# A change to a kernel

A Trainium2 kernel in raw Bass. Each change is traced through the code before it is run; then its result is given, and at the end why.

## The inputs

From the reference program:

~~~python
kernel_name = 'mk_vit_tower_postln_d2_tok_img768_r4_7edb49'
~~~

The reference program's inputs, by name, type and shape:

~~~text
x: float32 [64, 224, 224, 3]
L0_tok_W: float32 [192, 768]
L0_tok_b: float32 [192]
L0_tok_cls_token: float32 [1, 1, 192]
L0_tok_pos_embed: float32 [1, 197, 192]
L0_attn_W_qkv: float32 [192, 576]
L0_attn_b_qkv: float32 [576]
L0_attn_W_out: float32 [192, 192]
L0_attn_b_out: float32 [192]
L0_ffn_Wg: float32 [192, 4]
L0_ffn_bg: float32 [4]
L0_ffn_W1: float32 [4, 192, 768]
L0_ffn_b1: float32 [4, 768]
L0_ffn_W2: float32 [4, 768, 192]
L0_ffn_b2: float32 [4, 192]
L1_attn_sc_token: float32 [1, 196, 192]
L1_attn_W_qkv: float32 [192, 576]
L1_attn_W_proj: float32 [192, 192]
L1_attn_b_proj: float32 [192]
L1_ffn_w1: float32 [192, 768]
L1_ffn_b1: float32 [768]
L1_ffn_w2: float32 [768, 192]
L1_ffn_b2: float32 [192]
L1_ffn_router_w: float32 [192, 3]
L1_ffn_router_b: float32 [3]
L1_ffn_w_down: float32 [3, 192, 8]
L1_ffn_w_up: float32 [3, 8, 192]
~~~

## The kernel

This version passes the check below. Parts that the changes do not touch are left out, as marked.

~~~python
import concourse.bass as bass
from concourse import mybir
from contextlib import ExitStack
F32 = mybir.dt.float32
F16 = mybir.dt.float16
U32 = mybir.dt.uint32
I32 = mybir.dt.int32
ALU = mybir.AluOpType
ACT = mybir.ActivationFunctionType
AX = mybir.AxisListType
P = 128
E = 192
# ... lines 13 to 22 left out
CT = 3
CHUNK = CT * P
EPS = 1e-5
# ... lines 26 to 39 left out
        ins = nc.tensor.matmul(out, l, r, start=first and n == 0, stop=last and n == len(pairs) - 1)
# ... lines 41 to 51 left out
def setup(nc, loads_all, consts_d, masks, ident, ident16, sem, sb, sums, scratch, fill_d, tokens):
# ... lines 53 to 58 left out
    with nc.Block() as block:
# ... lines 60 to 89 left out
        def _(dve):
# ... lines 91 to 98 left out
            nc.vector.tensor_tensor(addend[:, :, :], pos[:, :, :], tokb[:, :, :], ALU.add)
# ... lines 100 to 121 left out
def attention(nc, layer, NB, src_d, dst_d, W, masks, ident, ident16, places, order, sem, sb, pb):
# ... lines 123 to 125 left out
    kcol = lambda g: slice(NG * P + P * g, NG * P + P * g + P)
    vcol, ocol = slice(2 * NG * P, 2 * NG * P + E), slice(2 * NG * P + E, 2 * NG * P + 2 * E)
    scale = float(E) ** -0.5 if L0 else float(HD) ** -0.5
    qtiles = token_tiles(NT)
    NKEYS = NT if L0 else NT + NSC
    NTE = NT + 1
    U = 3 if L0 else 6
    BG = U // NG
    SETS = 2 * BG
    GT = NG * NT
    n_ = lambda s: f"a{layer}_{s}"
    xtok = [sb(n_(f"xtok{i}"), [P, 2, 256 if not L0 else E], F32) for i in range(2)]
    xsp = sb(n_("xsp"), [P, 2, 2 * E], F16)
    xs = [sb(n_(f"xs{i}"), [P, 3, NTE], F16) for i in range(2)]
    xres = [sb(n_(f"xres{i}"), [P, 2, E], F32) for i in range(2)]
    patches = [sb(n_(f"patch{i}"), [P, KD, NT], F32) for i in range(2)] if L0 else None
    ones2 = sb(n_("ones2"), [P, P], F16) if L0 else None
    ph = sb(n_("ph"), [P, KD, NT], F16) if L0 else None
    pl = sb(n_("pl"), [P, KD, NT], F16) if L0 else None
    kq = [sb(n_(f"kq{i}"), [P, 4, GT], F16) for i in range(2)]
    vaug = [sb(n_(f"v{i}"), [P, 2, HEADS, 32], F32) for i in range(2)]
    nmax = sb(n_("nmax"), [P, 2, NG * P], F16)
    probs = [[sb(n_(f"p{i}{kt}"), [P, HG, NT], F32) for kt in range(2)] for i in range(SETS)]
    osb = [sb(n_(f"o{i}"), [P, NG, NT], F32) for i in range(2)]
    rsum = sb(n_("rsum"), [P, 2, HEADS], F32)
    otok = sb(n_("otok"), [P, 2, E], F32)
    osp = sb(n_("osp"), [P, 2, 2 * E], F16)
    os = sb(n_("os"), [P, 3, NTE], F16)
# ... lines 154 to 162 stand in the diff
    place = None if L0 else [sb(n_(f"place{i}"), [P, 2], U32) for i in range(2)]
    if not L0:
        sctok = sb(n_("sctok"), [P, 2, E], F32)
        kqs = sb(n_("kqs"), [P, 2, GT], F16)
        vs = sb(n_("vs"), [P, 2, HEADS, 32], F32)
    FB = 4
    S = pb(n_("S"), [P, HG, 512], F32)
    F = pb(n_("F"), [P, FB, 512], F32)
    K1, K2, Q1, Q2 = range(4)
    projected = [(which, g) for g in range(NG) for which in "KQ"] if L0 else [("K", 0), ("K", 1), ("Q", 0), ("Q", 1),
                                                                             ("K", 2), ("Q", 2)]
    KQW = 1 if L0 else 2
    def part(ks, which, rows, g, t0, m):
        at = which * GT + g * NT + t0
        return ks[rows, :, :].rearrange("p a c -> p (a c)")[:, at:at + m]
    def parse(word):
        name, ahead = word[:-2], int(word[-2:])
        digits = name.lstrip("abcdefghijklmnopqrstuvwxyzTQ")
        return name[:len(name) - len(digits)], int(digits or 0), ahead
    table = {eng: [parse(word) for word in text.split()] for eng, text in order.items()}
    turns = {}
    for items in table.values():
        for kind in {x[0] for x in items}:
            when = {idx: n - ahead * len(items) for n, (x, idx, ahead) in enumerate(items) if x == kind}
            assert max(when.values()) - min(when.values()) < len(items)
            turns[kind] = sorted(when, key=when.get)
    MAXES, KQS = len(turns["max"]), len(turns["kq"])
    of_job = lambda n: projected[KQW * n:KQW * n + KQW]
# ... lines 191 to 214 left out
        for turn in range(6):
            used, given = [u - len(PE_jobs) for u in used], {}
            for n, (kind, idx, _) in enumerate(PE_jobs):
                size = WIDE if kind == "max" else 1
                at = min(range(FB - size + 1), key=lambda b: max(used[b:b + size]))
                given[kind, idx] = list(range(at, at + size))
                used[at:at + size] = [n] * size
        return given
    banks = banks_of_all()
    bank = lambda kind, idx=0: F[:, banks[kind, idx][0], :]
    def bank_pair(idx, m, cols):
        b = banks["max", idx][0]
        return F[0:m, b:b + WIDE, 0:cols]
    def bank_users(kind, idx, img):
        n = [x[:2] for x in PE_jobs].index((kind, idx))
        ahead, found = PE_jobs[n][2], []
        for b in banks[kind, idx]:
            for d in range(1, 4 * len(PE_jobs)):
                turn, at = divmod(n - d, len(PE_jobs))
                other, oidx, oahead = PE_jobs[at]
                back = oahead - ahead + turn
                if b in banks[other, oidx] and (not isinstance(img, int) or 0 <= img + back < NB):
                    if (other, oidx, back) not in found:
                        found.append((other, oidx, back))
                    break
        return found
    done = {kind: sem(n_(kind + "_done")) for kind in sorted(turns) if kind not in ("gather", "norm", "store", "load")}
    assert turns["pv"] == turns["oc"] == list(range(NG)) and turns["sc"] == turns["ex"] == list(range(U))
# ... lines 243 to 249 stand in the diff
    if not L0:
        ctx_loaded, ctx_split = sem(n_("ctx_loaded")), sem(n_("ctx_split"))
        ctx_pe, ctx_act, ctx_dve = sem(n_("ctx_pe")), sem(n_("ctx_act")), sem(n_("ctx_dve"))
        ctx_keys = sem(n_("ctx_keys"))
    DL = 1 if L0 else 2
    def loads_until(img, k):
        half = img // 2 if isinstance(img, int) else (img - k) // 2
        return 16 * DL * (half + 1)
    def present(t, ahead):
        return not isinstance(t, int) or 0 <= t + ahead < NB
    def run(eng, name, body):
        def one(t, i):
            for kind, idx, ahead in table[name]:
                if present(t, ahead):
                    body(kind, idx, t + ahead, (i + ahead) % 2)
        for t in range(-2, min(4, NB + 1)):
            one(t, t % 2)
        pairs = max(0, (NB - 8) // 2)
        if pairs:
            with eng.Fori(0, pairs) as pair:
                one(pair * 2 + 4, 0)
                one(pair * 2 + 5, 1)
        for t in range(4 + 2 * pairs, NB + 1):
            one(t, t % 2)
    at = lambda img, size: bass.ds(img, size) if not isinstance(img, int) else slice(img, img + size)
    even = lambda m: m + m % 2
    def three(out, ntok):
        return out[:, 0:3 * NTE // 2].bitcast(F16).rearrange("p (a t) -> p a t", a=3)[:, :, 0:ntok]
# ... lines 278 to 281 left out
    with nc.Block() as block:
# ... lines 283 to 305 left out
        def _(pe):
            pe.wait_ge(const_ready, 1)
            def halves_T(out, src, tiles):
                b16 = out[:, 0:3 * NTE // 2].bitcast(F16)
                for third in range(3):
                    for tt, (t0, m) in enumerate(tiles):
                        m = even(m)
                        ins = nc.tensor.transpose(b16[:, third * NTE + t0:third * NTE + t0 + m],
                                                  src[0:m, tt, third * P:third * P + P], ident16[0:m, 0:m])
# ... lines 315 to 330 left out
            def values(out, xv, tiles, bias):
                for tt, (t0, m) in enumerate(tiles):
                    ins = tokens_by_weights(out[0:m, tt * E:tt * E + E], xv, slice(t0, t0 + m), vcol, tt == 0, not bias)
                    if bias:
                        ins = nc.tensor.matmul(out[0:m, tt * E:tt * E + E], ones2[:, 0:m], W["bv2"][:, 0, :],
# ... lines 336 to 379 left out
            def maxima(n, k):
                which, tt, pr = max_job(n)
# ... lines 382 to 390 left out
                t0, m = qtiles[tt]
# ... lines 392 to 408 left out
            def body(kind, idx, img, k):
# ... lines 410 to 441 left out
                elif kind == "neg":
                    pe.wait_ge(done["maxr"], last("maxr", img))
                    b16 = out[:, 0:3 * NTE // 2].bitcast(F16)
                    for g in range(NG):
                        for tt, (t0, m) in enumerate(qtiles):
                            m = even(m)
                            ins = nc.tensor.transpose(b16[:, g * NTE + t0:g * NTE + t0 + m], nmax[0:m, tt, P * g:P * g + P],
# ... lines 449 to 459 left out
                else:
                    pe.wait_ge(done["os"], nth("os", 0, img))
                    for tt, (t0, m) in enumerate(qtiles):
                        ins = tokens_by_weights(out[0:m, tt * E:tt * E + E], os, slice(t0, t0 + m), ocol, tt == 0, True)
# ... lines 464 to 466 left out
        def _(act):
            def values_out(vd, out, tiles):
                for tt, (t0, m) in enumerate(tiles):
                    src = out[0:m, tt * E:tt * E + E].rearrange("p (h d) -> p h d", h=HEADS)
                    ins = nc.scalar.activation(vd[0:m, tt, :, 0:HD], src, ACT.Copy)
# ... lines 472 to 535 left out
        def _(dve):
# ... lines 537 to 545 left out
            def body(kind, idx, img, k):
                if kind == "tokr":
# ... lines 548 to 550 left out
                    ins = nc.vector.tensor_tensor(xtok[k][0:m, idx, :], bank("tok", idx)[0:m, 0:E],
                                                  W["addend"][0:m, idx, :], ALU.add)
                elif kind == "low":
                    dve.wait_ge(done["high"], nth("high", idx, img))
                    out = bank("kq", idx)[:, 0:KQW * NT].rearrange("p (g t) -> p g t", t=NT)
                    if L0:
                        which, g = of_job(idx)[0]
                        to, high, bias = (K1, K2, NG + g) if which == "K" else (Q2, Q1, g)
                        ins = nc.vector.scalar_tensor_tensor(slot(kq[k], to, g, g + 1), out, W["bqk"][:, bias:bias + 1],
                                                             slot(kq[k], high, g, g + 1), ALU.add, ALU.subtract)
# ... lines 561 to 565 left out
                elif kind == "maxr":
# ... lines 567 to 569 left out
                    which, tt, pr = max_job(idx)
                    if which == "both":
                        m = qtiles[tt][1]
                        src = bank_pair(idx, m, 2 * NT).rearrange("p h (s t) -> p h s t", s=2)
                        dst = nmax[0:m, tt, 0:2 * P].rearrange("p (s a h c) -> p a h s c", s=2, a=2, h=2)[:, pr, :, :, HD]
# ... lines 575 to 577 left out
                    else:
                        m = qtiles[tt][1]
                        src = bank_pair(idx, m, NKEYS)
                        dst = nmax[0:m, tt, P * which + 32 * WIDE * pr:P * which + 32 * WIDE * (pr + 1)].rearrange(
                            "p (h c) -> p h c", c=32)[:, :, HD]
                    with nc.allow_low_precision("a shift of the exponent, the same for all keys"):
                        ins = nc.vector.tensor_reduce(out=dst, in_=src, op=ALU.max, axis=AX.X, negate=True)
                elif kind == "qm":
                    dve.wait_ge(done["neg"], nth("neg", 0, img))
                    dve.wait_ge(done["low"], last("low", img))
                    q2 = kq[k][:, Q2, :].rearrange("p (g t) -> p g t", g=NG)
                    ins = nc.vector.tensor_tensor(q2, q2, three(bank("neg"), NT), ALU.add)
                elif kind == "dv":
                    dve.wait_ge(done["div"], nth("div", idx, img))
                    t0, m = qtiles[idx]
                    o = bank("div", idx)[0:m, 0:NG * P].rearrange("p (h c) -> p h c", h=HEADS)
                    nc.vector.reciprocal(rsum[0:m, idx, :], o[:, :, HD]).then_inc(rec_ready, 1)
                    dve.wait_ge(rec_ready, nth("dv", idx, img))
                    if turns["dv"][0] == idx:
                        wait(dve, done["osplit"], nth("osplit", 0, img - 1))
                    ins = nc.vector.tensor_tensor(otok[0:m, idx, :].rearrange("p (h d) -> p h d", h=HEADS), o[:, :, 0:HD],
                                                  rsum[0:m, idx, :].unsqueeze(2).broadcast_to([m, HEADS, HD]), ALU.mult)
                elif kind == "rr":
                    dve.wait_ge(done["oproj"], nth("oproj", 0, img))
                    dve.wait_ge(done["xres"], nth("xres", 0, img))
                    wait(dve, h_ready, 2 * img)
                    for tt, (t0, m) in enumerate(qtiles):
                        ins = nc.vector.tensor_tensor(r[0:m, tt, :], bank("oproj")[0:m, tt * E:tt * E + E],
                                                      xres[k][0:m, tt, :], ALU.add)
                elif kind == "st":
                    dve.wait_ge(done["rr"], nth("rr", 0, img))
                    for tt, (t0, m) in enumerate(qtiles):
                        ins = nc.vector.bn_stats(st6[0:m, tt, :], r[0:m, tt, :])
                else:
# ... lines 612 to 620 stand in the diff
        def _(pool):
            pool.memset(settle[:, :], 0.0)
            pool.memset(nmax[:, :, :], 0.0)
            for v in vaug + ([] if L0 else [vs]):
                pool.memset(v[:, :, :, HD + 1:32], 0.0)
                pool.memset(v[:, :, :, HD:HD + 1], 1.0)
            if not L0:
# ... lines 628 to 634 stand in the diff
                pool.tensor_scalar(ones2[:, :], ident[:, :], 0.0, masks[:, C_ROW01:C_ROW01 + 1], ALU.mult, ALU.add)
            pool.memset(rstd[:, :], 0.0).then_inc(const_ready, 1)
            pool.wait_ge(const_ready, 1)
            AT_SPLIT, AT_NORM, AT_GATHER, AT_KEYS = range(1, 5)
            def settled(site):
                pool.tensor_tensor(settle[:, site:site + 1], settle[:, 0:1], settle[:, 0:1], ALU.add)
            def split(dst, src, high_ready, n):
                settled(AT_SPLIT)
                pool.tensor_copy(dst[:, :, 0:E], src[:, :, 0:E]).then_inc(high_ready, 1)
                pool.wait_ge(high_ready, n)
                return pool.tensor_tensor(dst[:, :, E:2 * E], src[:, :, 0:E], dst[:, :, 0:E], ALU.subtract)
            def shifted_keys(ks):
                return pool.tensor_scalar(ks[:, K2, :], ks[:, K1, :], masks[:, C_HI:C_HI + 1],
                                          masks[:, C_ONE:C_ONE + 1], ALU.mult, ALU.add)
            cx = 0 if L0 else 1
            if not L0:
                pool.wait_ge(ctx_loaded, 16)
                split(xsp, sctok, xhi_ready, 1).then_inc(ctx_split, 1)
                pool.wait_ge(ctx_dve, NG)
                shifted_keys(kqs).then_inc(ctx_keys, 1)
            def body(kind, idx, img, k):
                if kind == "gather":
                    wait(pool, done["xres"], nth("xres", 0, img - 2))
                    wait(pool, done["xsplit"], nth("xsplit", 0, img - 2))
                    if not isinstance(img, int) or img >= 2:
                        pool.wait_ge(loaded[k], loads_until(img - 2, k))
                    where = places[:, img, :] if isinstance(img, int) else \
                        places[:, bass.ds(img, 1), :].rearrange("p a k -> p (a k)")
# ... lines 663 to 665 left out
                    for tt, (t0, m) in enumerate(qtiles):
                        rows = bass.IndirectOffsetOnAxis(ap=place[k][0:m, tt:tt + 1], axis=0)
                        pool.indirect_dma_start(xtok[k][0:m, tt, :].bitcast(I32), None, src_d, rows).then_inc(loaded[k], 16)
                    return
                if kind == "plow":
                    pool.wait_ge(done["phigh"], nth("phigh", 0, img))
                    ins = pool.tensor_tensor(pl[:, :, :], patches[k][:, :, :], ph[:, :, :], ALU.subtract)
                elif kind == "keys":
                    pool.wait_ge(done["low"], last("low", img))
                    settled(AT_KEYS)
                    ins = shifted_keys(kq[k])
                elif kind == "xsplit":
                    if L0:
                        pool.wait_ge(done["tokr"], last("tokr", img))
                    else:
                        pool.wait_ge(loaded[k], loads_until(img, k))
                    if not isinstance(img, int) or img > 0:
                        pool.wait_ge(done["xT"], nth("xT", 0, img - 1))
                    elif not L0:
                        pool.wait_ge(ctx_pe, 1)
                    ins = split(xsp, xtok[k], xhi_ready, img + cx + 1)
                elif kind == "osplit":
                    pool.wait_ge(done["dv"], last("dv", img))
                    wait(pool, done["oT"], nth("oT", 0, img - 1))
                    ins = split(osp, otok, ohi_ready, img + 1)
                elif kind == "xres":
                    if L0:
                        pool.wait_ge(done["tokr"], last("tokr", img))
                    else:
                        pool.wait_ge(loaded[k], loads_until(img, k))
                    wait(pool, done["rr"], nth("rr", 0, img - 2))
                    ins = pool.tensor_tensor(xres[k][:, :, :], xtok[k][:, :, 0:E],
# ... lines 698 to 704 stand in the diff
                    else:
                        pool.wait_ge(stored[k], (img - k) * 16)
                    settled(AT_NORM)
                    for tt, (t0, m) in enumerate(qtiles):
                        ins = pool.tensor_scalar(hout[k][0:m, tt, :], r[0:m, tt, :], mv[0:m, tt, 0:1],
                                                 rstd[0:m, tt:tt + 1], ALU.subtract, ALU.mult)
                        ins.then_inc(h_ready, 1)
                    return
                ins.then_inc(done[kind], 1)
            run(pool, "POOL", body)
def ffn(nc, NC, src_d, dst_d, W, ident16, sem, sb, pb):
    SL = KD
    LAG = 2
    GC = 32
    NR = 3
    LR = 32
    n_ = lambda s: f"f1_{s}"
    w1h, w1l, w2h, w2l = W["w1h"], W["w1l"], W["w2h"], W["w2l"]
    xtok = [sb(n_(f"xtok{i}"), [P, CT, E], F32) for i in range(2)]
    xsp = sb(n_("xsp"), [P, CT, 2 * E], F16)
    xs = [sb(n_(f"xs{i}"), [P, 3, CHUNK], F16) for i in range(2)]
    hid = [sb(n_(f"hid{i}"), [P, CHUNK], F32) for i in range(2)]
    hh = [sb(n_(f"hh{i}"), [P, CHUNK], F16) for i in range(3)]
    hl = [sb(n_(f"hl{i}"), [P, CHUNK], F16) for i in range(3)]
    acc = sb(n_("acc"), [P, CT, E], F32)
    xres = [sb(n_(f"xres{i}"), [P, CT, E], F32) for i in range(2)]
# ... lines 731 to 739 stand in the diff
    base_e = sb(n_("base_e"), [P, CT, NR], F32)
    ex = sb(n_("ex"), [P, CT, NR], F32)
    least = sb(n_("least"), [P, CT], F32)
    eq = sb(n_("eq"), [P, CT, NR + 1], F32)
    dropped = sb(n_("dropped"), [P, CT, NR], F32)
    kept = sb(n_("kept"), [P, CT, NR], F32)
    share = sb(n_("share"), [P, CT, NR], F32)
    den = sb(n_("den"), [P, CT], F32)
    comb = sb(n_("comb"), [P, CT, NR], F32)
    low = sb(n_("low"), [P, CT, NR * 8], F32)
    settle = sb(n_("settle"), [1, 2], F32)
    lowf = sb(n_("lowf"), [P, CT, NR * 8], F32)
    lowc = sb(n_("lowc"), [P, CT, 3 * LR], F16)
    lowT = [sb(n_(f"lowT{i}"), [3 * LR, CHUNK], F16) for i in range(2)]
    U = [pb(n_(f"U{i}"), [P, CHUNK], F32) for i in range(2)]
    Y = pb(n_("Y"), [P, CT, 512], F32)
    X = [pb(n_(f"X{i}"), [P, 512], F32) for i in range(2)]
    G = pb(n_("G"), [P, 512], F32)
    loaded = [sem(n_(f"loaded{i}")) for i in range(2)]
    xhi_ready = sem(n_("xhi_ready"))
    xsp_ready = sem(n_("xsp_ready"))
    xT_done = sem(n_("xT_done"))
    xs_ready = sem(n_("xs_ready"))
    gate_done = sem(n_("gate_done"))
    gate_step = sem(n_("gate_step"))
    ex_ready = sem(n_("ex_ready"))
    low_ready = sem(n_("low_ready"))
    lowT_done = sem(n_("lowT_done"))
    lowT_ready = sem(n_("lowT_ready"))
    up_done = sem(n_("up_done"))
    gelu_done = sem(n_("gelu_done"))
    hh_ready = sem(n_("hh_ready"))
    hl_ready = sem(n_("hl_ready"))
    down_done = sem(n_("down_done"))
    y_done = sem(n_("y_done"))
    y_read = sem(n_("y_read"))
    st_ready = sem(n_("st_ready"))
    rstd_ready = sem(n_("rstd_ready"))
    h_ready = sem(n_("h_ready"))
    stored = [sem(n_(f"stored{i}")) for i in range(2)]
# ... lines 780 to 786 stand in the diff
    lowT_bank = G[:, 0:CHUNK // 2].bitcast(F16)
    def loads_until(t, i):
        half = t // 2 if isinstance(t, int) else (t - i) // 2
        return 16 * (half + 1)
    def tok_view(d, t):
        s = slice(t * CHUNK, t * CHUNK + CHUNK) if isinstance(t, int) else bass.ds(t * CHUNK, CHUNK)
        return d[s, :].rearrange("(c p) f -> p c f", c=CT)
    def run(eng, body):
        def shifted(t, i, front, core, tail):
            if not isinstance(t, int) or t >= 0:
                body(t, i, front, core, tail)
        run_steps(eng, NC, shifted)
    def carried(t, n, core, tail):
        if n >= LAG:
            return (t, n - LAG) if core else None
        return (t - 1, SL - LAG + n) if tail else None
    with nc.Block() as block:
        @block.sync
        def _(sp):
            def load(t, i):
                sp.dma_start(xtok[i][:, :, :], tok_view(src_d, t)).then_inc(loaded[i], 16)
            def body(t, i, front, core, tail):
                j = 1 - i
                if front:
                    wait(sp, xres_ready, t)
                    load(t + 1, j)
                if tail:
                    sp.wait_ge(h_ready, CT * t)
                    sp.dma_start(tok_view(dst_d, t - 1), hout[j][:, :, :]).then_inc(stored[j], 16)
# ... lines 816 to 926 left out
        def _(dve):
            wide = lambda a: a.unsqueeze(2).broadcast_to([P, CT, NR])
            def router_choice(t):
                dve.wait_ge(low_ready, t + 1)
                nc.vector.tensor_tensor(lg[:, :, :], G[:, 0:CT * GC].rearrange("p (c k) -> p c k", c=CT)[:, :, 0:NR],
                                        W["bg"][:, 0:NR].unsqueeze(1).broadcast_to([P, CT, NR]),
                                        ALU.add).then_inc(gate_step, 1)
# ... lines 934 to 946 left out
            def router_shares(t):
# ... lines 948 to 952 left out
                nc.vector.scalar_tensor_tensor(share[:, :, :], ex[:, :, :], 1e-6, kept[:, :, :], ALU.mult,
                                               ALU.add).then_inc(gate_step, 1)
                dve.wait_ge(gate_step, GS * t + 9)
                nc.vector.tensor_reduce(out=den[:, :], in_=share[:, :, :], op=ALU.add, axis=AX.X).then_inc(gate_step, 1)
# ... lines 957 to 974 left out
            def body(t, i, front, core, tail):
                j = 1 - i
                for n in range(SL):
                    if tail and n == LAG - 1:
                        combine(t - 1, j)
                    if core:
                        dve.wait_ge(hh_ready, t * SL + n + 1)
                        nc.vector.tensor_tensor(hl[n % 3][:, :], hid[n % 2][:, :], hh[n % 3][:, :],
                                                ALU.subtract).then_inc(hl_ready, 1)
                    if core and n == 0:
                        router_choice(t)
                    if tail and n == LAG:
                        stats(t - 1)
                    if core and n == 3:
                        router_shares(t)
                    if core and n == 4:
                        combined_low(t)
                    if tail and n == 5:
                        dve.wait_ge(rstd_ready, t)
                        wait_stored(t, j)
                        for c in range(CT):
                            nc.vector.tensor_scalar(hout[j][:, c, :], acc[:, c, :], mv[:, c, 0:1], rstd[:, c:c + 1],
                                                    ALU.subtract, ALU.mult).then_inc(h_ready, 1)
            def combine(t, i):
                wait(dve, h_ready, CT * t)
                dve.wait_ge(xres_ready, t + 1)
                dve.wait_ge(y_done, t + 1)
                nc.vector.tensor_tensor(acc[:, :, :], Y[:, :, 0:E], xres[i][:, :, :], ALU.add).then_inc(y_read, 1)
            def stats(t):
                dve.wait_ge(y_read, t + 1)
# ... lines 1005 to 1015 stand in the diff
                else:
                    dve.wait_ge(stored[j], (t - 1 - j) * 8)
            dve.wait_ge(const_ready, 1)
            run(dve, body)
# ... lines 1020 to 1026 stand in the diff
            pool.memset(eq[:, :, 0:1], 1.0)
            pool.memset(eq[:, :, NR:NR + 1], 0.0)
            pool.memset(rstd[:, :], 0.0).then_inc(const_ready, 1)
            def split(t, i):
                pool.wait_ge(loaded[i], loads_until(t, i))
                wait(pool, xT_done, 2 * t)
                pool.tensor_tensor(settle[:, 1:2], settle[:, 0:1], settle[:, 0:1], ALU.add)
                pool.tensor_copy(xsp[:, :, 0:E], xtok[i][:, :, :]).then_inc(xhi_ready, 1)
                pool.wait_ge(xhi_ready, t + 1)
                pool.tensor_tensor(xsp[:, :, E:2 * E], xtok[i][:, :, :], xsp[:, :, 0:E], ALU.subtract).then_inc(xsp_ready, 1)
            def residual(t, i):
                wait(pool, y_read, t - 1)
                pool.tensor_tensor(xres[i][:, :, :], xtok[i][:, :, :],
                                   W["b2"][:, 0:1, :].broadcast_to([P, CT, E]), ALU.add).then_inc(xres_ready, 1)
            pool.wait_ge(const_ready, 1)
            split(0, 0)
            residual(0, 0)
            def body(t, i, front, core, tail):
                j = 1 - i
                if front:
                    split(t + 1, j)
                if core:
                    pool.wait_ge(gate_step, GS * t + 4)
# ... lines 1050 to 1056 stand in the diff
def route(nc, NC, src_d, sorted_d, place_d, W, weights, ident, rc_d, tri_d, ones_d, table, places, sem, sb, pb):
    n_ = lambda s: f"rt_{s}"
    RING = 6
    WRING, WCOLS = 4, 768
    pieces = []
    for src, hi, lo, size, _ in weights:
        for c in range(0, size, WCOLS):
            m, most = min(WCOLS, size - c), lo.shape[1]
            pieces.append((src[:, c:c + m], hi[:, c:c + m], lo[:, c:min(c + m, most)] if c < most else None, m))
    assert len(pieces) < NC
    raw = [sb(n_(f"raw{i}"), [P, WCOLS], F32) for i in range(WRING)]
    with_lo = lambda p: sum(x[2] is not None for x in pieces[:max(0, p)])
    rc = sb(n_("rc"), [P, NEXP + 2 * SLOTS_X], F32)
    tri, ones = sb(n_("tri"), [P, P], F16), sb(n_("ones"), [P, P], F16)
    xtok = [sb(n_(f"xtok{i}"), [P, CT, 256], F32) for i in range(RING)]
    xT = [sb(n_(f"xT{i}"), [P, 2, CHUNK], F32) for i in range(2)]
    lg = sb(n_("lg"), [P, CT, NEXP], F32)
    top = sb(n_("top"), [P, CT], F32)
    seen = sb(n_("seen"), [P, CT, NEXP + 1], F32)
    chosen = [sb(n_(f"chosen{i}"), [P, CT, NEXP], F16) for i in range(2)]
    base = sb(n_("base"), [P, NEXP], F32)
    at = sb(n_("at"), [P, CT, NEXP], F32)
    place = sb(n_("place"), [P, NC * CT], U32)
    place_f, place_t = sb(n_("place_f"), [P, P], F32), sb(n_("place_t"), [P, P], U32)
    count = sb(n_("count"), [P, NEXP], F32)
    over = sb(n_("over"), [P, NEXP, SLOTS_X], F32)
    need = sb(n_("need"), [P, NEXP], F32)
    cum = sb(n_("cum"), [P, NEXP - 1], F32)
# ... lines 1085 to 1114 left out
    with nc.Block() as block:
# ... lines 1116 to 1194 left out
        def _(dve):
# ... lines 1196 to 1203 left out
            then(nc.vector.tensor_scalar(base[:, :], rc[:, C_REG], 0.0, None, ALU.add))
            for t in steps:
                n = t + 1
                if 0 <= n < NC:
# ... lines 1208 to 1210 left out
                    nc.vector.tensor_tensor(lg[:, :, :], G[i][:, :].rearrange("p (c k) -> p c k", c=CT), bias,
                                            ALU.add).then_inc(gate_read, 1)
# ... lines 1213 to 1221 left out
                if t >= 0:
# ... lines 1223 to 1225 left out
                    then(nc.vector.tensor_tensor(at[:, :, :], R[i][:, 0:CT * NEXP].rearrange("p (c e) -> p c e", c=CT),
                                                 base[:, :].unsqueeze(1).broadcast_to([P, CT, NEXP]), ALU.add))
                    then(nc.vector.tensor_tensor(at[:, :, :], at[:, :, :], chosen[i][:, :, :], ALU.mult))
                    nc.vector.tensor_tensor(base[:, :], base[:, :], R[i][:, CT * NEXP:CT * NEXP + NEXP],
                                            ALU.add).then_inc(rank_read, 1)
                    with nc.allow_low_precision("whole numbers below 2 ** 24"):
                        nc.vector.tensor_reduce(out=place[:, CT * t:CT * t + CT], in_=at[:, :, :], op=ALU.add,
# ... lines 1233 to 1243 left out
            then(nc.vector.tensor_scalar(table[:, 2, 0:NEXP], base[:, :], 0.0, None, ALU.add))
            then(nc.vector.tensor_tensor(count[:, :], base[:, :], rc[:, C_REG], ALU.subtract))
            then(nc.vector.tensor_tensor(over[:, :, :], more(count[:, :], NEXP), steps_c, ALU.is_gt))
            then(nc.vector.tensor_reduce(out=need[:, :], in_=over[:, :, :], op=ALU.add, axis=AX.X))
            then(nc.vector.tensor_tensor(cum[:, 0:1], need[:, 0:1], need[:, 0:1], ALU.max))
            for e in range(1, NEXP - 1):
                then(nc.vector.tensor_tensor(cum[:, e:e + 1], cum[:, e - 1:e], need[:, e:e + 1], ALU.add))
            then(nc.vector.tensor_tensor(past[:, :, :], slots_c, more(cum[:, :], NEXP - 1), ALU.is_ge))
            then(nc.vector.tensor_tensor(first[:, :, :], past[:, :, :], more(need[:, 0:NEXP - 1], NEXP - 1), ALU.mult))
            then(nc.vector.tensor_reduce(out=expert[:, :], in_=past[:, :, :].rearrange("p e s -> p s e"), op=ALU.add,
                                         axis=AX.X))
            then(nc.vector.tensor_reduce(out=start[:, :], in_=first[:, :, :].rearrange("p e s -> p s e"), op=ALU.add,
                                         axis=AX.X))
            then(nc.vector.tensor_scalar(table[:, 0, :], expert[:, :], 0.0, None, ALU.add))
            then(nc.vector.tensor_tensor(start[:, :], rc[:, C_SLOT], start[:, :], ALU.subtract))
            then(nc.vector.tensor_scalar(start[:, :], start[:, :], float(CHUNK), None, ALU.mult))
            nc.vector.scalar_tensor_tensor(table[:, 1, :], expert[:, :], float(REGION), start[:, :], ALU.mult,
                                           ALU.add).then_inc(table_ready, 1)
# ... lines 1262 to 1264 left out
        @block.gpsimd
        def _(pool):
            pool.memset(zero[:, :], 0.0)
            pool.memset(places[:, :, :], 0)
            pool.memset(place_f[:, :], 0.0)
            pool.memset(seen[:, :, 0:1], 0.0).then_inc(const_ready, 1)
            for t in range(NC):
                i = t % RING
                pool.wait_ge(place_ready, t + 1)
                for c in range(CT):
                    at_c = place[:, CT * t + c:CT * t + c + 1]
                    pool.indirect_dma_start(sorted_d, bass.IndirectOffsetOnAxis(ap=at_c, axis=0),
                                            xtok[i][:, c, :].bitcast(I32), None).then_inc(scattered[i], 16)
            for i in range(RING):
                pool.wait_ge(scattered[i], 16 * CT * len(range(i, NC, RING)))
def expert_ffn(nc, NC, NB, src_d, dst_d, place_d, places, W, table, ident, sem, sb, pb):
    LAG = 2
    FRONT = 3
    SL = KD
    n_ = lambda s: f"x_{s}"
    w1h, w1l, w2h, w2l = W["w1h"], W["w1l"], W["w2h"], W["w2l"]
    xtok = [sb(n_(f"xtok{i}"), [P, CT, 256], F32) for i in range(2)]
    xh = [sb(n_(f"xh{i}"), [P, 2, CHUNK], F16) for i in range(2)]
    xl = [sb(n_(f"xl{i}"), [P, CHUNK], F16) for i in range(2)]
    hid = [sb(n_(f"hid{i}"), [P, CHUNK], F32) for i in range(2)]
    hh = [sb(n_(f"hh{i}"), [P, CHUNK], F16) for i in range(3)]
    hl = [sb(n_(f"hl{i}"), [P, CHUNK], F16) for i in range(3)]
    acc = sb(n_("acc"), [P, CT, E], F32)
    xres = [sb(n_(f"xres{i}"), [P, CT, E], F32) for i in range(2)]
# ... lines 1294 to 1302 stand in the diff
    loaded = [sem(n_(f"loaded{i}")) for i in range(2)]
    stored = [sem(n_(f"stored{i}")) for i in range(2)]
    placed = sem(n_("placed"))
    xT_done = sem(n_("xT_done"))
    xh_ready = sem(n_("xh_ready"))
    xl_ready = sem(n_("xl_ready"))
    up_done = sem(n_("up_done"))
    gelu_done = sem(n_("gelu_done"))
    hh_ready = sem(n_("hh_ready"))
    hl_ready = sem(n_("hl_ready"))
    down_done = sem(n_("down_done"))
    y_done = sem(n_("y_done"))
    y_read = sem(n_("y_read"))
    xres_ready = sem(n_("xres_ready"))
    st_ready = sem(n_("st_ready"))
# ... lines 1318 to 1324 stand in the diff
    def slot(eng, row, t, most):
        at = table[0:1, row, t:t + 1] if isinstance(t, int) else table[0:1, row, bass.ds(t, 1)]
        return eng.value_load(at, min_val=0, max_val=most)
    def expert_of(eng, t):
        return slot(eng, 0, t, NEXP - 1)
    def rows_of(eng, d, t):
        return d[bass.ds(slot(eng, 1, t, NEXP * REGION - CHUNK), CHUNK), :].rearrange("(c p) f -> p c f", c=CT)
    def run(eng, body):
        run_steps(eng, NC, body)
    with nc.Block() as block:
        @block.sync
        def _(sp):
            def body(t, i, front, core, tail):
                j = 1 - i
                if front:
                    here = rows_of(sp, src_d, t + 1)
                    wait(sp, xres_ready, t)
                    sp.dma_start(xtok[j][:, :, :].bitcast(I32), here).then_inc(loaded[j], 16)
                if tail:
                    there = rows_of(sp, dst_d, t - 1)
                    sp.wait_ge(h_ready, CT * t)
                    sp.dma_start(there[:, :, 0:E], hout[j][:, :, :].bitcast(I32)).then_inc(stored[j], 16)
                    sp.dma_start(there[:, :, E:256], hout[j][:, :, EA:E].bitcast(I32)).then_inc(stored[j], 16)
            run(sp, body)
            for i in range(2):
                sp.wait_ge(stored[i], 32 * ((NC + 1 - i) // 2))
        @block.tensor
        def _(pe):
# ... lines 1353 to 1406 left out
        def _(act):
            for tt, (t0, m) in enumerate(token_tiles(NT)):
                there = place_d[0:NB * NT, :].rearrange("(b n) o -> n b o", n=NT)[t0:t0 + m, :, :]
                act.dma_start(places[0:m, :, tt:tt + 1], there, allow_slow_non_contiguous=True).then_inc(placed, 16)
# ... lines 1411 to 1443 left out
        def _(dve):
# ... lines 1445 to 1449 left out
                                        ALU.subtract).then_inc(xl_ready, 1)
            def body(t, i, front, core, tail):
                j = 1 - i
                for n in range(SL if core else LAG + 3):
                    if tail and n == LAG - 1:
                        combine(t - 1, j)
                    if core:
                        dve.wait_ge(hh_ready, t * SL + n + 1)
                        nc.vector.tensor_tensor(hl[n % 3][:, :], hid[n % 2][:, :], hh[n % 3][:, :],
                                                ALU.subtract).then_inc(hl_ready, 1)
                    if n == FRONT and front:
                        split(t + 1, j)
                    if tail and n == LAG:
                        stats(t - 1)
                    if tail and n == LAG + 2:
                        dve.wait_ge(rstd_ready, t)
                        wait_stored(t, j)
                        for c in range(CT):
                            nc.vector.tensor_scalar(hout[j][:, c, :], acc[:, c, :], mv[:, c, 0:1], rstd[:, c:c + 1],
                                                    ALU.subtract, ALU.mult).then_inc(h_ready, 1)
            def combine(t, i):
                wait(dve, h_ready, CT * t)
                dve.wait_ge(xres_ready, t + 1)
                for c in range(CT):
                    dve.wait_ge(y_done, CT * t + c + 1)
                    nc.vector.tensor_tensor(acc[:, c, :], Y[c][:, :], xres[i][:, c, :], ALU.add).then_inc(y_read, 1)
            def stats(t):
                for c in range(CT):
# ... lines 1478 to 1488 stand in the diff
                else:
                    dve.wait_ge(stored[j], (t - 1 - j) * 16)
            dve.wait_ge(const_ready, 1)
            split(0, 0)
            def shifted(t, i, front, core, tail):
                if not isinstance(t, int) or t >= 0:
                    body(t, i, front, core, tail)
# ... lines 1496 to 1502 stand in the diff
                    pool.wait_ge(loaded[i], loads_until(t, i))
                    wait(pool, y_read, CT * (t - 1))
                    e = expert_of(pool, t)
                    pool.wait_ge(xT_done, 2 * t + 2)
                    pool.tensor_tensor(xres[i][:, :, :], xtok[i][:, :, 0:E],
                                       W["b2"][:, bass.ds(e, 1), :].broadcast_to([P, CT, E]),
# ... lines 1509 to 1515 stand in the diff
            run(pool, shifted)
def vit_tower(nc, NB, a, out):
    NC = -(-NB * NT // CHUNK)
    TOK = NC * CHUNK
    scratch = [nc.dram_tensor(f"h{n}", (TOK, E), F32, kind="Internal").ap() for n in (0, 2)]
    grouped = [nc.dram_tensor(f"grouped{n}", (NEXP * REGION, 256), I32, kind="Internal").ap() for n in range(2)]
    place_d = nc.dram_tensor("place_d", (TOK, 1), U32, kind="Internal").ap()
    flat = lambda t: t[:, :].rearrange("p a -> p a") if len(t.shape) == 2 else t[:, :, :].rearrange("p a b -> p (a b)")
    with ExitStack() as whole:
        keep = lambda name, shape, dt: whole.enter_context(nc.sbuf_tensor("sb_" + name, shape, dt))
        masks, ident, ident16 = keep("masks", [P, C_N], F32), keep("ident", [P, P], F32), keep("ident16", [P, P], F16)
        table, places = keep("table", [P, 3, SLOTS_X], I32), keep("places", [P, NB, 2], U32)
        loads, later = [], []
        def halves(name, src, shape, late=False, lo_tiles=None):
            hi = keep(name + "_hi", shape, F16)
            lo = keep(name + "_lo", [P, lo_tiles or shape[1], shape[2]], F16)
            size = 1
            for s in shape[1:]:
                size *= s
            (later if late else loads).append((flat(src), flat(hi), flat(lo), size, P))
            return hi, lo
        def single(name, src, shape):
            t = keep(name, shape, F32)
            size = 1
            for s in shape[1:]:
                size *= s
            loads.append((flat(src), flat(t), None, size, shape[0]))
            return t
# ... lines 1544 to 1686 left out
~~~

## The check

Each version is built for the chip and then run in the instruction-level simulator with its race detector on. The run must end, and the outputs must be finite and agree with the reference within bounds. A version can fail by a data race, a semaphore race, a deadlock, NaN or inf, wrong values, a read of memory that it has not written, or a refusal by the build. The simulator fills memory that was never written with NaN and refuses most reads of bytes that still belong to an earlier tile.

## Change 1, to the kernel above

~~~diff
--- before.py
+++ after.py
@@ -154,9 +154,7 @@
     r = sb(n_("r"), [P, 2, E], F32)
     st6 = sb(n_("st6"), [P, 2, 6], F32)
     mv = sb(n_("mv"), [P, 2, 2], F32)
-    ve = sb(n_("ve"), [P, 2], F32)
     rstd = sb(n_("rstd"), [P, 2], F32)
-    mhalf = sb(n_("mhalf"), [P, 2], F32)
     hout = [sb(n_(f"h{i}"), [P, 2, E], F32) for i in range(2)]
     settle, tick = sb(n_("settle"), [1, 5], F32), sb(n_("tick"), [1, 1], F32)
     bk_lo = sb(n_("bk_lo"), [P, NG], F32) if L0 else None
@@ -243,7 +241,7 @@
     loaded = [sem(n_(f"loaded{i}")) for i in range(2)]
     stored = [sem(n_(f"stored{i}")) for i in range(2)]
     xhi_ready, ohi_ready = sem(n_("xhi_ready")), sem(n_("ohi_ready"))
-    rec_ready, st_ready, rstd_ready = sem(n_("rec_ready")), sem(n_("st_ready")), sem(n_("rstd_ready"))
+    rec_ready, rstd_ready = sem(n_("rec_ready")), sem(n_("rstd_ready"))
     h_ready = sem(n_("h_ready"))
     const_ready, bias_ready = sem(n_("const_ready")), sem(n_("bias_ready"))
     place_ready = sem(n_("place_ready"))
@@ -612,9 +610,7 @@
                     dve.wait_ge(done["st"], nth("st", 0, img))
                     nc.vector.memset(tick[:, :], 0.0)
                     for tt, (t0, m) in enumerate(qtiles):
-                        nc.vector.bn_aggr(mv[0:m, tt, :], st6[0:m, tt, :]).then_inc(st_ready, 1)
-                    dve.wait_ge(st_ready, 2 * (img + 1))
-                    ins = nc.vector.tensor_scalar(ve[:, :], mv[:, :, 1], EPS, None, ALU.add)
+                        ins = nc.vector.bn_aggr(mv[0:m, tt, :], st6[0:m, tt, :])
                 ins.then_inc(done[kind], 1)
             run(dve, "DVE", body)
         @block.gpsimd
@@ -628,7 +624,6 @@
                 pool.memset(kqs[:, :, :], 0.0)
             pool.memset(otok[:, :, :], 0.0)
             pool.memset(mv[:, :, :], 1.0)
-            pool.memset(mhalf[:, :], -0.5)
             for x in xtok:
                 pool.memset(x[:, :, :], 0.0)
             if L0:
@@ -698,7 +693,7 @@
                                              W["bo"][:, :].unsqueeze(1).broadcast_to([P, 2, E]), ALU.add)
                 else:
                     pool.wait_ge(done["spread"], nth("spread", 0, img))
-                    pool.tensor_tensor(rstd[:, :], ve[:, :], mhalf[:, :], ALU.pow).then_inc(rstd_ready, 1)
+                    pool.tensor_scalar(rstd[:, :], mv[:, :, 1], EPS, -0.5, ALU.add, ALU.pow).then_inc(rstd_ready, 1)
                     pool.wait_ge(rstd_ready, img + 1)
                     if isinstance(img, int):
                         wait(pool, stored[k], 32 * ((img - k) // 2))
@@ -731,9 +726,7 @@
     hout = [sb(n_(f"h{i}"), [P, CT, E], F32) for i in range(2)]
     st6 = sb(n_("st6"), [P, CT, 6], F32)
     mv = sb(n_("mv"), [P, CT, 2], F32)
-    ve = sb(n_("ve"), [P, CT], F32)
     rstd = sb(n_("rstd"), [P, CT], F32)
-    mhalf = sb(n_("mhalf"), [P, CT], F32)
     lg = sb(n_("lg"), [P, CT, NR], F32)
     top = sb(n_("top"), [P, CT], F32)
     below = sb(n_("below"), [P, CT, NR], F32)
@@ -780,7 +773,7 @@
     const_ready = sem(n_("const_ready"))
     xres_ready = sem(n_("xres_ready"))
     GS = 15
-    NS = 2 * CT + 1
+    NS = 2 * CT
     FRONT = 3
     LOWT = 5
     halves_of = lambda bank, a: bank[:, 0:CHUNK].bitcast(F16).rearrange("p (a t) -> p a t", a=2)[:, a, :]
@@ -1005,11 +998,8 @@
                 for c in range(CT):
                     nc.vector.bn_stats(st6[:, c, :], acc[:, c, :]).then_inc(st_ready, 1)
                 dve.wait_ge(st_ready, NS * t + CT)
-                nc.vector.memset(ve[:, :], 0.0)
                 for c in range(CT):
                     nc.vector.bn_aggr(mv[:, c, :], st6[:, c, :]).then_inc(st_ready, 1)
-                dve.wait_ge(st_ready, NS * t + 2 * CT)
-                nc.vector.tensor_scalar(ve[:, :], mv[:, :, 1], EPS, None, ALU.add).then_inc(st_ready, 1)
             def wait_stored(t, j):
                 if isinstance(t, int):
                     wait(dve, stored[j], 16 * ((t - 1 - j) // 2))
@@ -1020,7 +1010,6 @@
         @block.gpsimd
         def _(pool):
             pool.memset(settle[:, :], 0.0)
-            pool.memset(mhalf[:, :], -0.5)
             pool.memset(base_e[:, :, :], 2.718281828459045)
             for k in range(3):
                 pool.memset(lowc[:, :, LR * k:LR * k + 8], 0.0)
@@ -1050,7 +1039,7 @@
                     pool.tensor_tensor(ex[:, :, :], base_e[:, :, :], below[:, :, :], ALU.pow).then_inc(ex_ready, 1)
                 if tail:
                     pool.wait_ge(st_ready, NS * t)
-                    pool.tensor_tensor(rstd[:, :], ve[:, :], mhalf[:, :], ALU.pow).then_inc(rstd_ready, 1)
+                    pool.tensor_scalar(rstd[:, :], mv[:, :, 1], EPS, -0.5, ALU.add, ALU.pow).then_inc(rstd_ready, 1)
                 if front:
                     residual(t + 1, j)
             run(pool, body)
@@ -1294,9 +1283,7 @@
     hout = [sb(n_(f"h{i}"), [P, CT, E], F32) for i in range(2)]
     st6 = sb(n_("st6"), [P, CT, 6], F32)
     mv = sb(n_("mv"), [P, CT, 2], F32)
-    ve = sb(n_("ve"), [P, CT], F32)
     rstd = sb(n_("rstd"), [P, CT], F32)
-    mhalf = sb(n_("mhalf"), [P, CT], F32)
     U = [pb(n_(f"U{i}"), [P, CHUNK], F32) for i in range(2)]
     Y = [pb(n_(f"Y{i}"), [P, E], F32) for i in range(CT)]
     X = [pb(n_(f"X{i}"), [P, CHUNK], F32) for i in range(2)]
@@ -1318,7 +1305,7 @@
     rstd_ready = sem(n_("rstd_ready"))
     h_ready = sem(n_("h_ready"))
     const_ready = sem(n_("const_ready"))
-    NS = 2 * CT + 1
+    NS = 2 * CT
     def loads_until(t, i):
         half = t // 2 if isinstance(t, int) else (t - i) // 2
         return 16 * (half + 1)
@@ -1478,11 +1465,8 @@
                     dve.wait_ge(y_read, CT * t + c + 1)
                     nc.vector.bn_stats(st6[:, c, :], acc[:, c, :]).then_inc(st_ready, 1)
                 dve.wait_ge(st_ready, NS * t + CT)
-                nc.vector.memset(ve[:, :], 0.0)
                 for c in range(CT):
                     nc.vector.bn_aggr(mv[:, c, :], st6[:, c, :]).then_inc(st_ready, 1)
-                dve.wait_ge(st_ready, NS * t + 2 * CT)
-                nc.vector.tensor_scalar(ve[:, :], mv[:, :, 1], EPS, None, ALU.add).then_inc(st_ready, 1)
             def wait_stored(t, j):
                 if isinstance(t, int):
                     wait(dve, stored[j], 32 * ((t - 1 - j) // 2))
@@ -1496,7 +1480,6 @@
             run(dve, shifted)
         @block.gpsimd
         def _(pool):
-            pool.memset(mhalf[:, :], -0.5)
             pool.memset(rstd[:, :], 0.0).then_inc(const_ready, 1)
             def body(t, i, front, core, tail):
                 if core:
@@ -1509,7 +1492,7 @@
                                        ALU.add).then_inc(xres_ready, 1)
                 if tail:
                     pool.wait_ge(st_ready, NS * t)
-                    pool.tensor_tensor(rstd[:, :], ve[:, :], mhalf[:, :], ALU.pow).then_inc(rstd_ready, 1)
+                    pool.tensor_scalar(rstd[:, :], mv[:, :, 1], EPS, -0.5, ALU.add, ALU.pow).then_inc(rstd_ready, 1)
             def shifted(t, i, front, core, tail):
                 if not isinstance(t, int) or t >= 0:
                     body(t, i, front, core, tail)
~~~

### Trace

1. The hunks in order.
- Attention, allocations: `ve` [P,2] and `mhalf` [P,2] go. `mv`, `rstd` and `st6` stay.
- Attention, semaphores: `st_ready` goes.
- Attention, DVE "spread": the increments of `st_ready`, the wait on it and the add into `ve` go. `ins` becomes the last `bn_aggr`, which increments `done["spread"]`.
- Attention, Pool setup: `memset(mhalf)` goes.
- Attention, Pool "norm": `tensor_tensor(ve, mhalf, pow)` becomes `tensor_scalar(rstd, mv[:, :, 1], EPS, -0.5, add, pow)`.
- ffn: `ve` and `mhalf` go, `NS` falls from `2 * CT + 1` to `2 * CT`, `memset(ve)`, one wait and the add go from `stats`, the `mhalf` memset goes, and Pool gets the fused instruction.
- expert_ffn: the same set.

2. Operands of the new instruction. The destination is `rstd` in SBUF, F32, [P,2] or [P,CT]. The source `mv[:, :, 1]` is [P,2] or [P,CT], F32, with an element step of 2. Both start at partition 0, and dim 0 is the partition, as the SBUF page of the Trainium skill demands. Neither is in PSUM, so GpSimd may reach both. The step is 8 bytes, not over the 8-byte mark at which a Pool read becomes slower. The argument order (out, in, scalar1, scalar2, op0, op1) matches `pool.tensor_scalar(ks[:, K2, :], ks[:, K1, :], ..., ..., ALU.mult, ALU.add)`. Two float immediates are given. `ALU.pow` already runs on Pool as a `tensor_tensor` for `ex`. Could the scalar form of pow be refused there? The printed lines hold no such instruction on Pool, and the Trainium skill does not say. Some doubt remains, with no line against it.

3. Arithmetic. The old path made var + 1e-5 in an F32 buffer and raised it to -0.5. The new one makes (var + EPS) ** -0.5, with op0 first and then op1. The order is add, then pow, which is the wanted one; a swapped pair would give var**EPS - 0.5. Variance is nonnegative and EPS positive, so the base is positive and no NaN or inf arises. At most a rounding of the intermediate differs.

4. Is every byte of `mv[:, :, 1]` written in attention before Pool reads it? `bn_aggr(mv[0:m, tt, :], ...)` fills only m rows of each tile, and the second tile may be shorter than 128. The Pool setup keeps `pool.memset(mv[:, :, :], 1.0)`, ahead of `pool.memset(rstd[:, :], 0.0).then_inc(const_ready, 1)` and `pool.wait_ge(const_ready, 1)`. Rows past m hold 1.0, and rstd there is close to 1, finite. The old add also read all of `mv[:, :, 1]`. No unwritten read arises. In ffn and expert_ffn the loop `for c in range(CT)` writes `mv[:, c, :]` over all 128 partitions for c = 0, 1, 2, so nothing is left over.

5. RAW in attention: does `done["spread"]` cover both tiles? Instructions for img 0 are bn_aggr tile 0 (no increment), then bn_aggr tile 1 (+1 on `done["spread"]`). Pool waits `nth("spread", 0, img)`. The VectorE queue is strict FIFO, and the perf-mode page says that the next op does not start until the pipe empties, with the caveat that this does not make a same-engine read of the result safe. Here the reader is on another engine and waits for the increment attached to the later writer. The earlier aggregate has its whole pipe ahead of that completion. The r tiles rely on the same shape: "rr" writes two tiles, only the last increments, and "st" waits `done["rr"]` before reading both. The two aggregates write disjoint bytes, so there is no WAW.

6. Does `bn_aggr` still see finished `st6`? Yes: `dve.wait_ge(done["st"], nth("st", 0, img))` stays ahead of it, and so does the `tick` memset.

7. WAR in attention: Pool now reads the variance column of `mv`, so the next `bn_aggr` must follow that read. Pool's order for img: pow read, `rstd_ready` wait at img + 1, then the two `hout` instructions, each `.then_inc(h_ready, 1)`. DVE "rr" for img + 1 waits `wait(dve, h_ready, 2 * img)` with the new img, so for img = 1 it needs 2. "st" and "spread" of image 1 then follow through `done["rr"]` and `done["st"]`. For a middle image 5 the wait is 10, which only the norm of image 4 completes. `rstd_ready` was passed before those increments, so all Pool cores have finished the pow read. This closes on the "rr" wait, in the Fori trips as well, since the values are linear in img.

8. Does anything printed still name attention's `st_ready`? Its only users were the removed increment and wait. Lines 283 to 305 and the other omitted parts cannot be checked. `rec_ready` and `rstd_ready` remain defined. The norm's mean read `mv[0:m, tt, 0:1]` was already ordered by `done["spread"]`.

9. Counts in ffn with NS = 6, CT = 3. `stats(0)` runs at body t = 1: bn_stats take `st_ready` from 0 to 3; the wait is 6·0 + 3 = 3; bn_aggr take it to 6. Pool at t = 1 waits 6·1 = 6. `stats(1)`: 7, 8, 9, wait 9, then 12; Pool at t = 2 waits 12. For stats(k) the totals are 6k + 3 and 6k + 6, and Pool's wait at t = k + 1 is 6(k + 1). The last tail is t = NC, with a wait of 6·NC and a total of 6·NC. There is no seventh increment left and no wait for one, so no deadlock. Had NS stayed 7 Pool would wait for 7 with 6 available; both definitions are changed.

10. Can one of these waits be met by another increment? All increments of `st_ready` come from DVE in program order. Could the bn_stats of the next chunk run past Pool's wait? Between them stands `dve.wait_ge(rstd_ready, t)` at n == 5 of ffn, and at `LAG + 2` = 4 of expert_ffn. Pool therefore has passed `NS * t` before value NS·t + 1 can occur. That closes the semaphore race.

11. WAR on `mv` in ffn and expert_ffn: Pool reads `mv[:, :, 1]` at t and increments `rstd_ready` to t. DVE waits `rstd_ready` ≥ t before normalising chunk t - 1, and `stats(t)` comes in the next body. Example: the bn_aggr of chunk 1 at t = 2 follows the t = 1 wait for 1. It is ordered.

12. RAW on DVE's own mean: the removed wait `NS * t + 2 * CT` also guarded a same-engine dependency. Is `mv[:, c, 0:1]` in the `hout` instruction read stale? Between them stands `dve.wait_ge(rstd_ready, t)`, and Pool reaches that increment only after `st_ready` = 6t, the completion of the last `bn_aggr`. The chain DVE, Pool, DVE keeps it ordered.

13. WAR on `rstd`: DVE's `hout` instructions of chunk t - 2 read it, and Pool overwrites it at t. `combine(t - 1)` starts with a wait on `h_ready` at CT·(t - 1), covering those reads, and the statistics and Pool's wait follow.

14. The removed `memset(ve)` stood between a wait and `bn_aggr`. Its data was overwritten, and the read of `st6` stays behind `dve.wait_ge(st_ready, NS * t + CT)`. Nothing depends on it.

15. The removed `mhalf` memsets carried no increment. `const_ready` still comes from the `rstd` memset in all three functions. `ve` is not named in any printed remaining line. Space shrinks.

16. Weighing. The riskiest new access is Pool's read of `mv` in attention, which closes forwards on `done["spread"]` and backwards on `wait(dve, h_ready, 2 * img)`. The changed counts agree at 6 per chunk. What remains is whether add-then-pow as a Pool `tensor_scalar` is accepted, and unseen lines. The forecast is a pass.

Verdict before the run: it passes the check (chance of passing: 88 in 100).

### Result

The version was refused by the build.

~~~text
AssertionError: tensor_scalar on nc.gpsimd: op0=add and op1=pow must each be one of bypass, add, subtract, mult, max, min, is_equal, is_gt, is_ge, is_le, is_lt, the Pool engine's TENSOR_SCALAR op set (neuron-cc: NCC_IXCG966 "Instruction engine check failed (Pool)"; a bit-vector op pair is a Vector-engine-only form there, NCC_IBIR766). not_equal and the bit-vector ops run on nc.vector.tensor_scalar; divide, pow, mod and abs_max on neither engine's tensor_scalar
  line 709, in _: run(pool, "POOL", body)
  line 264, in run: one(t, t % 2)
  line 262, in one: body(kind, idx, t + ahead, (i + ahead) % 2)
  line 696, in body: pool.tensor_scalar(rstd[:, :], mv[:, :, 1], EPS, -0.5, ALU.add, ALU.pow).then_inc(rstd_ready, 1)
~~~

## Trying a fix

The message says that op1=pow is outside the Pool engine's TENSOR_SCALAR op set and that no engine's tensor_scalar has it; op0=add is in the set. Line 696, the changed norm line `pool.tensor_scalar(rstd[:, :], mv[:, :, 1], EPS, -0.5, ALU.add, ALU.pow)`, set it off. The same line stands in ffn and expert_ffn and would be refused next. Pow was accepted as `tensor_tensor`, which needs its exponent as a tensor, so `mhalf` and its memsets must return. The add can stay on Pool, as a tensor_scalar into `rstd`, with `ve` and the vector add still gone. Pool then reads its own result, so a wait must stand between the two: `rstd_ready` now counts two per image or chunk, and its printed waits follow.

~~~diff
--- before.py
+++ after.py
@@ -156,4 +156,5 @@
     mv = sb(n_("mv"), [P, 2, 2], F32)
     rstd = sb(n_("rstd"), [P, 2], F32)
+    mhalf = sb(n_("mhalf"), [P, 2], F32)
     hout = [sb(n_(f"h{i}"), [P, 2, E], F32) for i in range(2)]
     settle, tick = sb(n_("settle"), [1, 5], F32), sb(n_("tick"), [1, 1], F32)
@@ -625,4 +626,5 @@
             pool.memset(otok[:, :, :], 0.0)
             pool.memset(mv[:, :, :], 1.0)
+            pool.memset(mhalf[:, :], -0.5)
             for x in xtok:
                 pool.memset(x[:, :, :], 0.0)
@@ -694,6 +696,8 @@
                 else:
                     pool.wait_ge(done["spread"], nth("spread", 0, img))
-                    pool.tensor_scalar(rstd[:, :], mv[:, :, 1], EPS, -0.5, ALU.add, ALU.pow).then_inc(rstd_ready, 1)
-                    pool.wait_ge(rstd_ready, img + 1)
+                    pool.tensor_scalar(rstd[:, :], mv[:, :, 1], EPS, None, ALU.add).then_inc(rstd_ready, 1)
+                    pool.wait_ge(rstd_ready, 2 * img + 1)
+                    pool.tensor_tensor(rstd[:, :], rstd[:, :], mhalf[:, :], ALU.pow).then_inc(rstd_ready, 1)
+                    pool.wait_ge(rstd_ready, 2 * img + 2)
                     if isinstance(img, int):
                         wait(pool, stored[k], 32 * ((img - k) // 2))
@@ -728,4 +732,5 @@
     mv = sb(n_("mv"), [P, CT, 2], F32)
     rstd = sb(n_("rstd"), [P, CT], F32)
+    mhalf = sb(n_("mhalf"), [P, CT], F32)
     lg = sb(n_("lg"), [P, CT, NR], F32)
     top = sb(n_("top"), [P, CT], F32)
@@ -984,5 +989,5 @@
                         combined_low(t)
                     if tail and n == 5:
-                        dve.wait_ge(rstd_ready, t)
+                        dve.wait_ge(rstd_ready, 2 * t)
                         wait_stored(t, j)
                         for c in range(CT):
@@ -1011,4 +1016,5 @@
         def _(pool):
             pool.memset(settle[:, :], 0.0)
+            pool.memset(mhalf[:, :], -0.5)
             pool.memset(base_e[:, :, :], 2.718281828459045)
             for k in range(3):
@@ -1040,5 +1046,7 @@
                 if tail:
                     pool.wait_ge(st_ready, NS * t)
-                    pool.tensor_scalar(rstd[:, :], mv[:, :, 1], EPS, -0.5, ALU.add, ALU.pow).then_inc(rstd_ready, 1)
+                    pool.tensor_scalar(rstd[:, :], mv[:, :, 1], EPS, None, ALU.add).then_inc(rstd_ready, 1)
+                    pool.wait_ge(rstd_ready, 2 * t - 1)
+                    pool.tensor_tensor(rstd[:, :], rstd[:, :], mhalf[:, :], ALU.pow).then_inc(rstd_ready, 1)
                 if front:
                     residual(t + 1, j)
@@ -1285,4 +1293,5 @@
     mv = sb(n_("mv"), [P, CT, 2], F32)
     rstd = sb(n_("rstd"), [P, CT], F32)
+    mhalf = sb(n_("mhalf"), [P, CT], F32)
     U = [pb(n_(f"U{i}"), [P, CHUNK], F32) for i in range(2)]
     Y = [pb(n_(f"Y{i}"), [P, E], F32) for i in range(CT)]
@@ -1450,5 +1459,5 @@
                         stats(t - 1)
                     if tail and n == LAG + 2:
-                        dve.wait_ge(rstd_ready, t)
+                        dve.wait_ge(rstd_ready, 2 * t)
                         wait_stored(t, j)
                         for c in range(CT):
@@ -1481,4 +1490,5 @@
         @block.gpsimd
         def _(pool):
+            pool.memset(mhalf[:, :], -0.5)
             pool.memset(rstd[:, :], 0.0).then_inc(const_ready, 1)
             def body(t, i, front, core, tail):
@@ -1493,5 +1503,7 @@
                 if tail:
                     pool.wait_ge(st_ready, NS * t)
-                    pool.tensor_scalar(rstd[:, :], mv[:, :, 1], EPS, -0.5, ALU.add, ALU.pow).then_inc(rstd_ready, 1)
+                    pool.tensor_scalar(rstd[:, :], mv[:, :, 1], EPS, None, ALU.add).then_inc(rstd_ready, 1)
+                    pool.wait_ge(rstd_ready, 2 * t - 1)
+                    pool.tensor_tensor(rstd[:, :], rstd[:, :], mhalf[:, :], ALU.pow).then_inc(rstd_ready, 1)
             def shifted(t, i, front, core, tail):
                 if not isinstance(t, int) or t >= 0:
~~~

All three sites now use add in a Pool `tensor_scalar` and pow in the `tensor_tensor` form that built before. The new waits want 2·img + 1 and 2·img + 2, or 2t - 1 and 2t, which the two increments per image or chunk supply. Space stays below the first version's, since `ve` remains gone. Remaining risks are a left-out user of `rstd_ready`, the `None` scalar on Pool, and a race in the changed statistics that the refusal hid. A pass is likely. Chance of passing: 87 in 100.

The patched version passed the check.

The pass confirms that add is accepted in a Pool `tensor_scalar` with `None` as second scalar, that pow is accepted as a `tensor_tensor`, and that the doubled counts on `rstd_ready` agree. The patch cures the fault. It gives up the single Pool instruction and the removal of `mhalf`; `ve` and the vector add stay gone. All three sites were mended together, and the message named only the one in attention, so no run shows the refusal of the other two. The patched version was not run on a chip.

## Why change 1 failed

The rule is that an ALU op is legal only for an opcode on an engine, not for the engine as a whole. It comes from the compiler's op set for that opcode on Pool, which the build applies as each instruction is emitted. Before the change the opcode protected these lines: the exponent came as a tensor filled with -0.5, and the add of `EPS` ran apart from pow, on the Vector engine.

On a chip. The build refuses this version, so no program exists and nothing reaches a chip.

The trace in hindsight. Step 2 went wrong. It asked "Could the scalar form of pow be refused there?" and answered "Some doubt remains, with no line against it". It took the argument order from `shifted_keys`, which uses `ALU.mult, ALU.add`, and took pow from the `tensor_tensor` for `ex`. It then treated the two together as near enough to legal. An op that is legal in one opcode was assumed legal in another.

The printed code pointed the other way. The kernel kept a whole buffer `mhalf` filled with -0.5, and took every printed pow, also the one with the constant buffer `base_e`, as a `tensor_tensor`. It made the add of `EPS` separately. A fused scalar form would have made `mhalf` and that add needless.

Step 5 leaned on the VectorE drain more than it can bear: the Trainium skill's page on VectorE says that a next instruction which is not held starts earlier. The counts of steps 7 and 9 to 13 recount correctly, but they concern ordering, which the refused build never reached. The patched version keeps `NS = 2 * CT` and the shortened statistics, and it passed.

To carry over. When a change moves an ALU op to another opcode or engine, as when a `tensor_tensor` with a constant tensor is folded into a `tensor_scalar`, check each ALU op against the op set of the new opcode on its engine. A constant-filled buffer such as `mhalf` is a sign that the scalar form may not be allowed.
